# A change to a kernel

A Trainium2 kernel in raw Bass. Each change is traced through the code before it is run; then its result is given, and at the end why.

## The inputs

From the reference program:

~~~python
kernel_name = 'mk_seq_preln_d1_jaxref_r8_7ce3b1'
~~~

The reference program's inputs, by name, type and shape:

~~~text
L0_attn_x: float32 [4, 1024, 128]
L0_attn_Wqkv: float32 [128, 384]
L0_attn_Wout: float32 [128, 128]
L0_ffn_group_centroids: float32 [8, 128]
L0_ffn_expert_centroids: float32 [32, 128]
L0_ffn_bias: float32 [32]
L0_ffn_wg: float32 [32, 128, 256]
L0_ffn_wu: float32 [32, 128, 256]
L0_ffn_wd: float32 [32, 256, 128]
L0_ffn_sg: float32 [128, 256]
L0_ffn_su: float32 [128, 256]
L0_ffn_sd: float32 [256, 128]
~~~

## The kernel

This version passes the check below. Parts that the changes do not touch are left out, as marked.

~~~python
from collections import namedtuple
from contextlib import ExitStack
import concourse.bass as bass
from concourse import mybir
F32 = mybir.dt.float32
F32R = mybir.dt.float32r
BF16 = mybir.dt.bfloat16
U32 = mybir.dt.uint32
ALU = mybir.AluOpType
ACT = mybir.ActivationFunctionType
AX = mybir.AxisListType
P = 128
H, DH, WIN = 16, 8, 64
HALF = DH // 2
STRIP = 64
NS = P // STRIP
NG = H // NS
Q_PARTS = (0, 1, 2, 0, 1, 0)
K_PARTS = (0, 0, 0, 1, 1, 2)
PEN_ROW = len(Q_PARTS) * DH
PW = 2 * P
NX = 4
NU = PW // P * H // 4
NEG = -1e30
NE, NGR, TOPG, TOPK = 32, 8, 4, 4
# ... lines 26 to 31 left out
def constants(N, T):
# ... lines 33 to 35 left out
    theta = (1.0 / np.float32(10000.0) ** (np.arange(HALF, dtype=np.float32) / np.float32(HALF))).astype(np.float32)
    freq = (np.arange(T).astype(np.float32)[None, :] * theta[p % HALF][:, None]).astype(np.float32)
    sign = np.where(p % DH < HALF, -1.0, 1.0)[:, None]
    kb = np.arange(P)[None, :]
    head_rows = np.zeros((P, NG), np.float32)
    for s in range(NS):
        for part in range(2):
            head_rows[STRIP * s + part * NG:STRIP * s + (part + 1) * NG] = np.eye(NG)
    fields = {
        "ident": np.eye(P),
        "before": (p[:, None] < p[None, :]),
# ... lines 47 to 53 stand in the diff
        "limit": np.tile((np.arange(NE) + 1) * cap, (P, 1)),
        "pair": ((p[:, None, None] * (N // P) + np.arange(N // P)[None, :, None]) * TOPK + np.arange(TOPK)).reshape(P, -1),
        "cos": np.cos(freq),
        "sin": np.sin(freq) * sign,
    }
    at, where = 0, {}
# ... lines 60 to 62 left out
    return np.concatenate([np.asarray(a, np.float32) for a in fields.values()], 1), where, cap
def block_kernel(nc, x, w_qkv, w_out, group_c, expert_c, bias, w_g, w_u, w_d, s_g, s_u, s_d, const, out, where, cap):
    BT, T, D = x.shape
    N = BT * T
    NT = N // P
    NP = N // PW
    NSLOT = NE * cap
    ST = cap // P
    ROW = D + 2
    OOB = float(1 << 20)
    QK_SCALE = float(DH) ** -0.5
    CH = cap // 2
    TAB = where["cos"][0]
    SHARED_EARLY = 2
    NR = 16
# ... lines 78 to 84 stand in the diff
    slots_d = nc.dram_tensor("expert_slots", [NSLOT, ROW], F32, kind="Internal").ap()
    pairs_d = nc.dram_tensor("pair_results", [N * TOPK, D], F32, kind="Internal").ap()
    qk_d = nc.dram_tensor("rotated_parts", [D, 6, N], BF16, kind="Internal").ap()
    slots_v = slots_d.rearrange("(e p j) c -> e p (j c)", p=P, j=ST)
    pairs_v = pairs_d.rearrange("(p t k) d -> t p (k d)", p=P, k=TOPK)
    with ExitStack() as ctx:
        def sb(name, shape, dt=F32, stack=None):
            return (stack or ctx).enter_context(nc.sbuf_tensor(name, shape, dt))
        def sem(name):
            return ctx.enter_context(nc.semaphore(name))
        bank = [ctx.enter_context(nc.psum_tensor(f"bank{i}", [P, 512], F32)) for i in range(8)]
# ... lines 96 to 99 left out
        def field(name):
            at, n = where[name]
            return cst[:, at:at + n]
        ident = field("ident")
        numbers = field("numbers")
        pair = field("pair")
        wqkv = sb("wqkv", [P, 3 * D])
        wsw = sb("wsw", [P, 2 * D])
# ... lines 108 to 114 stand in the diff
        mT = sb("mT", [P, PW], BF16)
        cent = sb("cent", [NGR + NE, D])
        cent_sq = sb("cent_sq", [NGR + NE, D])
# ... lines 118 to 134 left out
        r1 = sb("r1", [P, 2, PW])
        parts = sb("parts", [P, 3, 2, PW], BF16)
# ... lines 137 to 139 left out
        pvT = sb("pvT", [P, 2, 512])
# ... lines 141 to 145 left out
        es = sb("es", [P, 2, NE])
# ... lines 147 to 159 left out
        marks = sb("marks", [P, 2, 3, NE], BF16)
# ... lines 161 to 170 left out
        fill = sb("fill", [P, ST, ROW])
        zero = sb("zero", [P, TOPK * D])
# ... lines 173 to 175 left out
        with ExitStack() as attention_only:
            qS = sb("qS", [P, NX, NG, PW], BF16, attention_only)
            kS = sb("kS", [P, NX, NG, WIN + PW], BF16, attention_only)
            pt = sb("pt", [P, NU, 512], F32, attention_only)
            vals = sb("vals", [P, 2, 2, 2, H, 32], F32, attention_only)
# ... lines 181 to 184 left out
        yout = sb("yout", [P, 2, ST, D])
        rload = sb("rload", [P, NR, TOPK, D])
        results = [rload[:, 2 * c:2 * c + 2] for c in range(NR // 2)]
# ... lines 188 to 194 stand in the diff
        xgT_done xgT_hi xgT_lo wgu_hi wgu_lo gu_done h_act h_mul down_done y_evac ypair_ready yidx_ready half_sum comb_step stored""".split()
        S = namedtuple("Semaphores", names)(*[sem(n) for n in names])
        strips = [sem(f"strips{b}") for b in range(NX)]
# ... lines 198 to 203 left out
        def wait(eng, s, value):
            if not (isinstance(value, int) and value < 1):
                eng.wait_ge(s, value)
        def hold(eng):
            eng.nop(nofuse=True)
# ... lines 209 to 230 left out
        def _(sp):
            sp.dma_start(x_all[:, 0:4, :], x_v[:, 0:4, :]).then_inc(S.x_first, 16)
            sp.dma_start(cst[:, :], const[:, 0:TAB]).then_inc(S.const_loaded, 16)
            sp.dma_start(tabs[:, :, :], const[:, TAB:TAB + 2 * T].rearrange("p (w t) -> p w t", w=2))\
              .then_inc(S.tab_loaded, 16)
            sp.wait_ge(S.wqkv_loaded, 16)
            sp.dma_start(x_all[:, 4:NT, :], x_v[:, 4:NT, :]).then_inc(S.x_loaded, 16)
            def load_wgu(e, c):
                sp.dma_start(wgu[:, c, 0], w_g[e]).then_inc(wgu_arrived[c], 16)
                sp.dma_start(wgu[:, c, 1], w_u[e]).then_inc(wgu_arrived[c], 16)
            def load_wdn(e, c):
# ... lines 242 to 258 stand in the diff
                lead = WIN if m % NX else 0
                sp.wait_ge(S.split_hi, m + 1)
                sp.wait_ge(S.split_mid, m + 1)
                sp.wait_ge(S.split_lo, m + 1)
                sp.dma_start(qk_d[:, :, cols], parts[:, :, :, :].rearrange("p a w t -> p (a w) t"))\
                  .then_inc(S.qk_written, 16)
                wait(sp, S.p2_scores, NU * (m - NX + 1))
                sp.wait_ge(S.qk_written, 16 * (m + 1))
                for s in range(NS):
                    for r in range(len(Q_PARTS)):
                        rows = slice(STRIP * s + DH * r, STRIP * s + DH * (r + 1))
                        sp.dma_start(qS[rows, m % NX, :, :], by_strip[s, 2 * Q_PARTS[r], :, :, cols])\
                          .then_inc(strips[m % NX], 16)
# ... lines 272 to 280 stand in the diff
                if m == NX:
                    sp.dma_start(sgw[:, :], s_g).then_inc(S.w_loaded, 16)
                    sp.dma_start(suw[:, :], s_u).then_inc(S.w_loaded, 16)
                    sp.dma_start(sdw[:, :, :], s_d.rearrange("(c p) n -> p c n", c=2)).then_inc(S.w_loaded, 16)
# ... lines 285 to 287 left out
            for b in range(NB):
                sp.wait_ge(dispatched[b], 16 * 2 * TOPK * len(range(b, NP, NB)))
            for e in range(2):
                load_slots(e, e)
            def reload(e, c):
                sp.wait_ge(S.xgT_done, 2 * (e - 1))
                sp.wait_ge(S.ypair_ready, e - 1)
                load_slots(e, c)
                sp.wait_ge(S.wgu_lo, e - 1)
                load_wgu(e, c)
            def reload_down(e, c):
                sp.wait_ge(S.down_done, e - 1)
# ... lines 300 to 308 left out
            for b in range(2):
                sp.wait_ge(y_sent[b], 16 * ST * (NE // 2))
            sp.wait_ge(S.zeroed, 16 * NZERO)
            pairs_in = pairs_d.rearrange("(p t k) d -> p t (k d)", p=P, k=TOPK)
            def load_results(q):
                c = q % (NR // 2)
                sp.dma_start(results[c].rearrange("p t k d -> p (t k d)"),
# ... lines 316 to 318 left out
            for q in range(NR // 2, NT // 2):
                sp.wait_ge(S.comb_step, CSTEPS * (q - NR // 2 + 1))
                load_results(q)
        @block.gpsimd
# ... lines 323 to 328 stand in the diff
            g.memset(zero[:, :], 0.0).then_inc(S.zero_done, 1)
            g.memset(xT_all[:, 0:WIN], 0.0).then_inc(S.fills, 1)
            g.memset(mp[:, :, :, :], 0.0).then_inc(S.fills, 1)
            def step(n, f, p, s, w, r, z):
                y = z - 1 if z is not None else NP - 1 if n is None and f is None and r is None else None
                if z == 0:
                    y = None
                def dispatch(m, j, k):
                    g.indirect_dma_start(
                        out=slots_d, out_offset=bass.IndirectOffsetOnAxis(ap=sidx[:, m % NB, j, k:k + 1], axis=0),
                        in_=xfe[:, m % NB, j, k, :], in_offset=None, bounds_check=NSLOT - 1,
                        oob_is_err=False).then_inc(dispatched[m % NB], 16)
                def paced(maxima_done):
# ... lines 342 to 349 stand in the diff
                        pool.wait_ge(S.cent_len, 1)
                    g.tensor_tensor(pn[:, n % 2], ve1[:, :], mhalf[:, 0:2], ALU.pow).then_inc(S.n_pow, 1)
                if n == 0:
                    pool.wait_ge(S.cent_sum, 1)
                    g.tensor_scalar(cent_n[:, 1:2], cent_n[:, 0:1], 1e-24, None, ALU.max).then_inc(S.cent_len, 1)
# ... lines 355 to 365 stand in the diff
                    if f is not None:
                        pool.wait_ge(S.rope_sum, f + 1)
                        hold(pool)
                    dispatch(y, 1, 3)
                if z is not None:
                    if z == 0:
                        pool.wait_ge(S.filled, 16 * NFILL)
                    pool.wait_ge(S.xf_copied, 3 * z + 3)
                    pool.wait_ge(S.xf_ready, 2 * z + 2)
                    pool.wait_ge(S.gate_done, 2 * z + 2)
                    pool.wait_ge(S.slot_ready, z + 1)
# ... lines 377 to 394 stand in the diff
                for c in range(2):
                    e = 2 * i + c
                    pool.wait_ge(S.yidx_ready, e + 1)
                    for j in range(ST):
                        pool.wait_ge(S.y_evac, ST * e + (j + 1))
                        hold(pool)
# ... lines 401 to 405 left out
        def _(act):
# ... lines 407 to 410 left out
            act.dma_start(wout[:, :], w_out).then_inc(S.attn_w_loaded, 16)
            act.dma_start(bias_b[:, :], bias.rearrange("(o e) -> o e", o=1).broadcast_to([P, NE]))\
               .then_inc(S.attn_w_loaded, 16)
# ... lines 414 to 422 stand in the diff
                        wait(act, S.pv_done, 2 * (s - 1) + (j + 1))
                        for st in range(NS):
                            u = 4 * j + NS * c + st
                            act.wait_ge(S.p2_scores, NU * s + (u + 1))
                            a.activation(pt[:, u], bank[2 + st][:, :], ACT.Exp, scale=QK_SCALE).then_inc(S.exp_done, 1)
                def values_out(j):
                    if s is not None:
# ... lines 430 to 438 stand in the diff
                    wait(act, S.gate_done, 2 * z)
                    for j in range(2):
                        a.activation(ex4[:, j], ed4[:, j], ACT.Exp, accum_out=exs[:, j:j + 1]).then_inc(S.gate_exp, 1)
                exponentials(0, 1)
                if w is not None:
                    act.wait_ge(S.oT_done, w + 1)
                    a.copy(oT[:, :], bank[7][:, 0:PW]).then_inc(S.oT_evac, 1)
                if f is not None:
# ... lines 447 to 452 stand in the diff
                        a.copy(xfe[:, r % NB, j, 1:TOPK, 0:D],
                               xfe[:, r % NB, j, 0:1, 0:D].broadcast_to([P, TOPK - 1, D])).then_inc(S.xf_copied, 1)
                    a.copy(xfe[:, r % NB, :, :, D:D + 1],
# ... lines 456 to 458 left out
                if r is not None:
                    act.wait_ge(S.xfT_done, r + 1)
                    a.copy(xfT_all[:, r * PW:(r + 1) * PW], bank[5][:, 0:PW]).then_inc(S.xfT_evac, 1)
                exponentials(1, 0)
# ... lines 463 to 469 stand in the diff
                    a.copy(vals[:, b, :, 1, :, 0:DH], new).then_inc(S.v_evac, 1)
                    a.copy(vals[WIN:P, b, :, 0, :, 0:DH], new[0:WIN]).then_inc(S.v_evac, 1)
                    a.copy(vals[0:WIN, b, 1, 0, :, 0:DH], new[WIN:P, 0]).then_inc(S.v_evac, 1)
# ... lines 473 to 481 stand in the diff
                    act.wait_ge(S.mT_done, p + 1)
                    wait(act, S.p2_scores, NU * p)
                    a.copy(mT[:, :], bank[7][:, :].bitcast(BF16)[:, 0:PW]).then_inc(S.mT_evac, 1)
# ... lines 485 to 492 left out
            def expert_step(en, e, ed):
# ... lines 494 to 498 left out
                if en is not None:
                    act.wait_ge(wgu_arrived[en.b], 32 * (en.half + 1))
                    wait(act, S.gu_done, 8 * (en.n - 1))
                    a.copy(wgu_parts[:, en.b, 0], wgu[:, en.b]).then_inc(S.wgu_hi, 1)
# ... lines 503 to 505 left out
                if ed is not None:
                    act.wait_ge(S.down_done, ed.n + 1)
                    wait(act, y_sent[ed.b], 16 * ST * ed.half)
# ... lines 509 to 522 left out
        def _(pe):
            mm = nc.tensor.matmul
            pe.wait_ge(S.const_loaded, 16)
            pe.wait_ge(S.wqkv_loaded, 16)
# ... lines 527 to 532 stand in the diff
                    for st in range(NS):
                        rows = slice(STRIP * st, STRIP * (st + 1))
                        for hb in range(2):
                            mm(bank[st][hb * WIN:(hb + 1) * WIN, :].rearrange("p (c j) -> p c j", c=4),
                               ident_b[rows, rows], maskq_b[rows, :].unsqueeze(1).broadcast_to([STRIP, 4, P]),
                               start=True, stop=False, skip_group_check=True)
                    for i in range(4):
                        for st in range(NS):
                            rows = slice(STRIP * st, STRIP * (st + 1))
                            for hb in range(2):
                                at = j * P + hb * WIN
                                last = mm(bank[st][hb * WIN:(hb + 1) * WIN, i * P:(i + 1) * P],
                                          qS[rows, p % NX, 4 * c + i, at:at + WIN],
                                          kS[rows, p % NX, 4 * c + i, at:at + P],
                                          start=False, stop=(i == 3), skip_group_check=True)
                            if i == 3:
# ... lines 549 to 554 stand in the diff
                    for st in range(NS):
                        rows = slice(STRIP * st, STRIP * (st + 1))
                        mm(bank[2 + st][:, :].rearrange("p (c j) -> p c j", c=4), maskq_b[rows, :],
                           eye2_b[rows, :].unsqueeze(1).broadcast_to([STRIP, 4, P]),
                           start=True, stop=False, skip_group_check=True)
                    for i in range(4):
                        for st in range(NS):
                            rows = slice(STRIP * st, STRIP * (st + 1))
                            mm(bank[2 + st][:, i * P:(i + 1) * P], pick[rows, 4 * c + i, :], mT[rows, j * P:(j + 1) * P],
                               start=False, stop=False, skip_group_check=True)
                    for i in range(4):
                        for hb in range(2):
                            for st in range(NS):
                                rows = slice(STRIP * st, STRIP * (st + 1))
                                at = j * P + hb * WIN
                                last = mm(bank[2 + st][:, i * P + hb * WIN:i * P + (hb + 1) * WIN],
                                          kS[rows, s % NX, 4 * c + i, at:at + P],
                                          qS[rows, s % NX, 4 * c + i, at:at + WIN], start=False,
                                          stop=(i == 3 and hb == 1), skip_group_check=True)
                                if i == 3 and hb == 1:
                                    last.then_inc(S.p2_scores, 1)
                def weighted_values(j, c):
                    pe.wait_ge(S.exp_done, NU * s + 4 * j + NS * (c + 1))
                    if c == 0:
                        wait(pe, S.pv_evac, 2 * s + j)
                        wait(pe, S.onorm, 2 * s)
                    for i in range(0, 4, 2):
                        for hb in range(2):
                            for ii in (i, i + 1):
                                for st in range(NS):
                                    h = NS * (4 * c + ii) + st
                                    at = ii * P + hb * WIN
                                    to = h // 4 * P + hb * WIN
                                    last = mm(bank[6][32 * (h % 4):32 * (h % 4 + 1), to:to + WIN],
                                              vals[:, s % 2, j, hb, h, :], pt[:, 4 * j + NS * c + st, at:at + WIN],
# ... lines 590 to 607 stand in the diff
                    wait(pe, S.rope_s, f)
# ... lines 609 to 630 stand in the diff
                    if z is not None:
                        pe.wait_ge(S.pos_read, z + 1)
                    if s is not None:
                        pe.wait_ge(S.v_evac, 3 * s + 3)
                    wait(pe, S.rope_c, f)
                    cols = xT_all[:, WIN + f * PW:WIN + (f + 1) * PW]
                    for c in range(2):
                        last = mm(bank[4][:, c * PW:(c + 1) * PW], wqkv[:, c * D:(c + 1) * D], cols, start=True, stop=True)
                    last.then_inc(S.proj_done, 1)
                    for c in range(2):
                        last = mm(bank[5][:, c * PW:(c + 1) * PW], wsw[:, c * D:(c + 1) * D], cols, start=True, stop=True)
                    last.then_inc(S.proj_done, 1)
                    if f == 0:
# ... lines 644 to 657 stand in the diff
                    pe.wait_ge(S.onorm, 2 * w + 2)
                    for j in range(2):
                        last = nc.tensor.transpose(bank[7][:, j * P:(j + 1) * P], on[:, j], ident)
                    last.then_inc(S.oT_done, 1)
                if s is not None:
                    pe.wait_ge(S.v_evac, 3 * s + 3)
                    wait(pe, S.v_prev, s)
                    weighted_values(0, 0)
                    weighted_values(0, 1)
                if p is not None:
                    first_scores(1, 0)
                if w is not None:
                    pe.wait_ge(S.oT_evac, w + 1)
                    for j in range(2):
                        last = mm(bank[7][:, PW + j * D:PW + (j + 1) * D], oT[:, j * P:(j + 1) * P], wout[:, :],
                                  start=True, stop=True)
                    last.then_inc(S.wout_done, 1)
                if r is not None:
# ... lines 676 to 680 left out
                    for j in range(2):
                        last = nc.tensor.transpose(bank[5][:, j * P:(j + 1) * P], xfe[:, r % NB, j, 0, 0:D], ident)
                    last.then_inc(S.xfT_done, 1)
                if s is not None:
                    second_scores(1, 0)
                if p is not None:
                    if f is not None:
                        pe.wait_ge(S.rope_c, f + 1)
                    if z is not None:
                        pe.wait_ge(S.pos_read, z + 1)
                    wait(pe, S.v_evac, 3 * p)
                    for j in range(2):
                        at = WIN + p * PW + j * P
                        last = mm(bank[4][:, j * D:(j + 1) * D], xT_all[:, at:at + P], wqkv[:, 2 * D:3 * D],
                                  start=True, stop=True)
                    last.then_inc(S.v_done, 1)
                if p is not None:
                    first_scores(1, 1)
                if r is not None:
                    pe.wait_ge(S.xfT_evac, r + 1)
                    for j in range(2):
                        at = PW + j * (NGR + NE)
                        last = mm(bank[5][:, at:at + NGR + NE], xfT_all[:, r * PW + j * P:r * PW + (j + 1) * P],
                                  centT[:, :], start=True, stop=True)
                    last.then_inc(S.router_done, 1)
# ... lines 706 to 709 left out
                if p is not None:
# ... lines 711 to 713 left out
                    for j in range(2):
                        last = nc.tensor.transpose(bank[7][:, :].bitcast(BF16)[:, j * P:(j + 1) * P],
# ... lines 716 to 725 left out
            def shared_step(m, md):
# ... lines 727 to 735 left out
                if md is not None:
                    pe.wait_ge(S.sh_mul, 2 * md.n + 2)
                    wait(pe, S.sh_added, md.n - 1)
                    for j in range(4):
                        for h in range(2):
                            last = mm(bank[4 + md.b][:, j * D:(j + 1) * D], sact[:, md.b, h, j * P:(j + 1) * P],
                                      sdw[:, h, :], start=(h == 0), stop=(h == 1))
                    last.then_inc(S.sh_down, 1)
            shared_steps(shared_step, 0, SHARED_EARLY)
            pe.wait_ge(S.sh_added, SHARED_EARLY)
            def expert_step(en, e, ed):
                def gate_up(ch):
                    for h in range(2):
                        for w in range(2):
                            wait(pe, (S.h_act, S.h_mul)[w],
                                 4 * e.n + (2 * ch + h - 1) if not isinstance(e.n, int) or e.n else 2 * ch + h - 1)
                            for wp, xp in ((0, 0), (0, 1), (1, 0)):
                                last = mm(bank[2 + 2 * w + h][:, 0:CH],
# ... lines 754 to 756 left out
                            last.then_inc(S.gu_done, 1)
# ... lines 758 to 770 left out
                if ed is not None:
                    pe.wait_ge(wdn_arrived[ed.b], 16 * (ed.half + 1))
                    pe.wait_ge(S.h_mul, 4 * ed.n + 4)
                    wait(pe, S.y_evac, ST * ed.n)
                    for j in range(ST):
                        for h in range(2):
                            last = mm(bank[6 + j // 4][:, j % 4 * D:(j % 4 + 1) * D],
                                      hact[:, ed.b, h, j * P:(j + 1) * P], wdn[:, ed.b, h, :],
                                      start=(h == 0), stop=(h == 1))
                    last.then_inc(S.down_done, 1)
# ... lines 781 to 783 left out
            pe.wait_ge(S.h_act, 4 * NE)
            pe.wait_ge(S.h_mul, 4 * NE)
            shared_steps(shared_step, SHARED_EARLY, N // 512)
# ... lines 787 to 793 stand in the diff
                row = lambda t: x_all[:, t, :]
                by_group = lambda ap: ap.rearrange("p j (g e) -> p j g e", g=NGR)
                by_head = lambda bk: bk[:, :].rearrange("p (h d) -> p h d", h=H)
                def first_stats():
# ... lines 798 to 801 left out
                    for j in range(2):
                        dve.wait_ge(S.ln1, 6 * n + 1 + j)
                        hold(dve)
# ... lines 805 to 809 left out
                def first_norm():
                    dve.wait_ge(S.n_pow, n + 1)
                    wait(dve, S.xnT_done, n)
                    for j in range(2):
                        v.tensor_scalar(xn[:, j], row(2 * n + j), mv1[:, n % 2, j, 0:1], pn[:, n % 2, j:j + 1],
                                        ALU.subtract, ALU.mult).then_inc(S.xn_ready, 1)
                def maxima(j, c):
                    for st in range(NS):
                        u = 4 * j + NS * c + st
                        dve.wait_ge(S.p1_scores, NU * p + (u + 1))
                        v.tensor_reduce(mx[:, j, st, 4 * c:4 * c + 4], bank[st][:, :].rearrange("p (c j) -> p c j", c=4),
                                        AX.X, ALU.max).then_inc(S.p1_reduced, 1)
                top = mx[:, :, :, :].rearrange("p j s g -> p (j s) g")
                minus_part = lambda part: mp[:, :, :, part * NG:(part + 1) * NG].rearrange("p j s g -> p (j s) g")
                def minus():
# ... lines 825 to 831 stand in the diff
                                           ALU.subtract).then_inc(S.negm, 1)
                def rotate():
                    at = f % NX * PW
                    if f == 0:
                        dve.wait_ge(S.tab_loaded, 16)
                    for q, (t, bk, done) in enumerate(((ta, bank[4], S.rope_c), (tb, bank[5], S.rope_s))):
                        dve.wait_ge(S.proj_done, 2 * f + 1 + q)
                        v.tensor_tensor(t[:, :, :], bk[:, :].rearrange("p (c t) -> p c t", c=2),
                                        tabs[:, q:q + 1, at:at + PW].broadcast_to([P, 2, PW]), ALU.mult).then_inc(done, 1)
# ... lines 841 to 844 left out
                def rest():
                    dve.wait_ge(S.split_hi, f + 1)
                    wait(dve, S.split_mid, f)
                    v.tensor_tensor(r1[:, :, :], rr[:, :, :], parts[:, 0], ALU.subtract).then_inc(S.split_rest, 1)
                def low():
                    dve.wait_ge(S.split_mid, f + 1)
                    v.tensor_tensor(parts[:, 2], r1[:, :, :], parts[:, 1], ALU.subtract).then_inc(S.split_lo, 1)
                def normalise():
                    for j in range(2):
                        dve.wait_ge(S.pvT_done, 2 * w + j + 1)
                        v.reciprocal(rec[:, j], by_head(bank[7 - j])[:, :, DH]).then_inc(S.recip, 1)
                    wait(dve, S.oT_done, w)
                    for j in range(2):
                        dve.wait_ge(S.recip, 2 * w + j + 1)
                        v.tensor_tensor(on[:, j].rearrange("p (h d) -> p h d", h=H), by_head(bank[7 - j])[:, :, 0:DH],
                                        rec[:, j].unsqueeze(2).broadcast_to([P, H, DH]), ALU.mult).then_inc(S.onorm, 1)
                def add_attention():
                    dve.wait_ge(S.wout_done, w + 1)
                    xs = x_all[:, 2 * w:2 * w + 2, :]
                    v.tensor_tensor(xs, xs, bank[7][:, PW:2 * PW].rearrange("p (j d) -> p j d", j=2), ALU.add)\
                     .then_inc(S.x1_ready, 1)
                def second_stats():
                    dve.wait_ge(S.x1_ready, w + 1)
                    for j in range(2):
                        hold(dve)
                        v.bn_stats(st2[:, j], row(2 * w + j)).then_inc(S.ln2, 1)
                    for j in range(2):
                        dve.wait_ge(S.ln2, 8 * w + 1 + j)
                        hold(dve)
                        v.bn_aggr(mv2[:, w % 2, j], st2[:, j]).then_inc(S.ln2, 1)
                def lengths():
                    var = mv2[:, w % 2, :, 1]
                    dve.wait_ge(S.ln2, 8 * w + 4)
                    wait(dve, S.w_pow, w)
                    v.tensor_scalar(pin[:, 0], var, EPS, None, ALU.add).then_inc(S.ln2, 1)
                    dve.wait_ge(S.ln2, 8 * w + 5)
                    v.reciprocal(ve[:, 0], pin[:, 0]).then_inc(S.ln2, 1)
# ... lines 882 to 885 left out
                def second_norm():
# ... lines 887 to 927 left out
                def experts():
                    dve.wait_ge(S.route, 16 * r + 10)
                    for j in range(2):
                        hold(dve)
                        v.max(em8[:, j], es[:, j]).then_inc(S.route, 1)
                    for j in range(2):
                        dve.wait_ge(S.route, 16 * r + 11 + j)
                        hold(dve)
                        v.max_index(ei8[:, j], em8[:, j], es[:, j]).then_inc(S.route, 1)
# ... lines 937 to 939 left out
                def mark():
# ... lines 941 to 945 left out
                    wait(dve, S.pos_done, r - 1)
                    with nc.allow_low_precision("marks are 0 or 1"):
                        v.tensor_reduce(marks[:, r % 2, 1:3], oh[:, :, :, :].rearrange("p j k e -> p j e k"), AX.X, ALU.add)\
                         .then_inc(S.sel_ready, 1)
                def totals():
                    dve.wait_ge(S.sel_ready, r + 1)
                    wait(dve, S.acc_ready, r)
                    wait(dve, S.pos_done, r)
                    with nc.allow_low_precision("whole numbers under 256"):
                        v.tensor_reduce(marks[:, 1 - r % 2, 0], marks[:, r % 2].rearrange("p a e -> p e a"), AX.X, ALU.add)\
                         .then_inc(S.acc_ready, 1)
                def places():
                    dve.wait_ge(S.pos_done, z + 1)
                    both = bank[4][:, 0:2 * NE].rearrange("p (j e) -> p j e", j=2)
# ... lines 960 to 962 left out
                    v.scalar_tensor_tensor(place[:, :, :], over[:, :, :], OOB, both, ALU.mult, ALU.add)\
                     .then_inc(S.pos_read, 1)
                def chosen():
                    dve.wait_ge(S.pos_read, z + 1)
                    v.tensor_tensor(ohp[:, :, :, :], oh[:, :, :, :],
                                    place[:, :, :].unsqueeze(2).broadcast_to([P, 2, TOPK, NE]), ALU.mult).then_inc(S.slots, 1)
# ... lines 969 to 974 left out
                def gates():
# ... lines 976 to 978 left out
                    v.tensor_tensor(xfe[:, z % NB, :, :, D + 1], ex4[:, :, :],
                                    exr[:, :].unsqueeze(2).broadcast_to([P, 2, TOPK]), ALU.mult).then_inc(S.gate_done, 1)
                def at(m, operation, *args):
# ... lines 982 to 1010 stand in the diff
                    into = wsw[:, :].rearrange("p (m c i) -> p m c i", c=2, i=HALF)
                    given = wqkv[:, 0:2 * D].rearrange("p (m c i) -> p m c i", c=2, i=HALF)
# ... lines 1013 to 1015 left out
                    dve.wait_ge(S.strip_zero, 1)
                    v.tensor_copy(kS[:, 0, :, 0:WIN], field("pen").unsqueeze(2).broadcast_to([P, NG, WIN]))\
                     .then_inc(S.strip_pen, 1)
                if f == 0:
                    for copy in (v.tensor_copy(ident_b[:, :], ident),
                                 v.tensor_copy(before_b[:, :], field("before")),
# ... lines 1022 to 1024 left out
                        copy.then_inc(S.casts, 1)
# ... lines 1026 to 1028 left out
                    v.tensor_copy(centT[:, :], bank[0][:, 0:NGR + NE]).then_inc(S.centT_evac, 1)
# ... lines 1030 to 1122 left out
~~~

## The check

Each version is built for the chip and then run in the instruction-level simulator with its race detector on. The run must end, and the outputs must be finite and agree with the reference within bounds. A version can fail by a data race, a semaphore race, a deadlock, NaN or inf, wrong values, a read of memory that it has not written, or a refusal by the build. The simulator fills memory that was never written with NaN and refuses most reads of bytes that still belong to an earlier tile. The race detector takes semaphore waits and drains, with what follows from them, as order. Queue order serves between TensorE's matmuls and transposes, except in the row-tile case below; on another engine it does not order a compute instruction's write after an earlier compute instruction's read, whatever the distance. It also counts as data races, when nothing orders them, two engines on one PSUM bank and 32-partition quadrant, reads included; two matmuls from different row tiles of one tiling mode into one bank and quadrant; and two Pool instructions in which different Q7 cores both read or both write the same 16 partitions, the cores being counted from each operand's start partition. A wait on an engine's compute instruction covers its earlier compute instructions. Most reads of SBUF or PSUM bytes last written under another tensor's name are refused, padding included.

## Change 1, to the kernel above

~~~diff
--- before.py
+++ after.py
@@ -47,7 +47,7 @@
         "maskq": np.where((kb > p[:, None] % WIN) & (kb <= p[:, None] % WIN + WIN), 0.0, NEG),
         "eye2": (kb % WIN == p[:, None] % WIN),
         "head_rows": head_rows,
-        "one": (p % STRIP == PEN_ROW)[:, None],
+        "zero": np.zeros((P, 1)),
         "pen": np.where(p % STRIP == PEN_ROW, NEG, 0.0)[:, None],
         "numbers": np.tile(np.arange(NE), (P, 1)),
         "first": np.tile(np.arange(NE) * (cap // P), (P, 1)),
@@ -78,7 +78,7 @@
     CSTEPS = 2
     NB = 3
     NZERO = NT
-    NFILL = NE
+    NFILL = 8
     assert D == P and cap % P == 0 and NT % 2 == 0 and H * DH == D and T % PW == 0 and T // PW == NX
     x_v = x.rearrange("b (t p) d -> p (b t) d", p=P)
     out_v = out.rearrange("b (t p) d -> p (b t) d", p=P)
@@ -108,7 +108,8 @@
         wout = sb("wout", [P, D])
         ident_b = sb("ident_b", [P, P], BF16)
         before_b = sb("before_b", [P, P], BF16)
-        ones_b = sb("ones_b", [P, P], BF16)
+        ones_wide = sb("ones_wide", [P, PW], BF16)
+        ones_b = ones_wide[:, 0:P]
         maskq_b = sb("maskq_b", [P, P], BF16)
         eye2_b = sb("eye2_b", [P, P], BF16)
         pick = sb("pick", [P, NG, P], BF16)
@@ -188,7 +189,7 @@
         names = """const_loaded tab_loaded x_first x_loaded wqkv_loaded attn_w_loaded w_loaded cent_loaded fill_done zero_done
         filled zeroed cent_sum cent_len cent_unit centT_done centT_evac casts pick_cast fills swapped strip_ones strip_zero
         strip_pen ln1 n_pow xn_ready xnT_done xnT_evac proj_done rope_c rope_s rope_sum split_hi split_rest split_mid split_lo
-        qk_written v_done v_evac v_prev p1_scores p1_reduced negm mT_done mT_evac
+        qk_written v_done v_evac v_prev vals_zero p1_scores p1_reduced negm mT_done mT_evac
         p2_scores exp_done pv_done pv_evac pvT_done recip onorm oT_done oT_evac wout_done x1_ready ln2 w_pow xf_ready xf_copied
         xfT_done xfT_evac router_done sc_ready route gate_exp gate_done sel_ready acc_ready pos_done
         pos_read slots slot_ready sh_gu sh_act sh_mul sh_down sh_added
@@ -242,17 +243,16 @@
                 sp.dma_start(wdn[:, c], w_d[e].rearrange("(h p) n -> p h n", p=P)).then_inc(wdn_arrived[c], 16)
             def load_slots(e, c):
                 sp.dma_start(xg[:, c].rearrange("p j c -> p (j c)"), slots_v[e]).then_inc(xg_arrived[c], 16)
-            def fill_slots(es):
-                for e in es:
-                    sp.dma_start(slots_v[e], fill[:, :, :].rearrange("p j c -> p (j c)")).then_inc(S.filled, 16)
             def zero_pairs(ts):
                 for t in ts:
                     sp.dma_start(pairs_v[t], zero[:, :]).then_inc(S.zeroed, 16)
             by_strip = qk_d.rearrange("(g s d) a t -> s a d g t", s=NS, d=DH)
-            sp.wait_ge(S.fill_done, 3)
-            fill_slots(range(8))
-            sp.wait_ge(S.strip_ones, 1)
-            sp.wait_ge(S.strip_zero, 1)
+            sp.wait_ge(S.strip_zero, 2)
+            sp.wait_ge(S.casts, 1)
+            for s in range(NS):
+                at = STRIP * s + PEN_ROW
+                sp.dma_start(qS[at:at + 1].rearrange("p x g t -> p (x g) t"),
+                             ones_wide[at:at + 1, :].unsqueeze(1).broadcast_to([1, NX * NG, PW])).then_inc(S.strip_ones, 16)
             sp.wait_ge(S.strip_pen, 1)
             for m in range(NP):
                 cols = slice(m * PW, (m + 1) * PW)
@@ -272,9 +272,7 @@
                         sp.dma_start(kS[rows, m % NX, :, WIN - lead:WIN + PW],
                                      by_strip[s, 2 * K_PARTS[r] + 1, :, :, m * PW - lead:(m + 1) * PW])\
                           .then_inc(strips[m % NX], 16)
-                if m < 3:
-                    fill_slots(range(8 + 8 * m, 16 + 8 * m))
-                elif m < 11:
+                if 3 <= m < 11:
                     if m == 3:
                         sp.wait_ge(S.zero_done, 1)
                     zero_pairs(range(4 * (m - 3), 4 * (m - 2)))
@@ -323,6 +321,7 @@
         def _(pool):
             g = nc.gpsimd
             g.memset(mhalf[:, :], -0.5).then_inc(S.cent_len, 1)
+            g.memset(qS[:, :, :, :].rearrange("p x g t -> p (x g t)").bitcast(F32), 0.0).then_inc(S.strip_zero, 1)
             g.memset(fill[:, :, 0:D], 0.0).then_inc(S.fill_done, 1)
             g.memset(fill[:, :, D:D + 1], OOB).then_inc(S.fill_done, 1)
             g.memset(fill[:, :, D + 1:ROW], 0.0).then_inc(S.fill_done, 1)
@@ -342,8 +341,6 @@
                     if p is not None:
                         pool.wait_ge(S.p1_reduced, NU * p + maxima_done)
                         hold(pool)
-                if y is not None:
-                    dispatch(y, 1, 0)
                 if n is not None:
                     pool.wait_ge(S.ln1, 6 * n + 6)
                     if n == 0:
@@ -355,11 +352,14 @@
                     pool.wait_ge(S.cent_len, 2)
                     g.tensor_tensor(cent_n[:, 2:3], cent_n[:, 1:2], mhalf[0:NGR + NE, 0:1], ALU.pow)\
                      .then_inc(S.cent_len, 1)
-                    g.memset(vals[:, :, :, :, :, :], 0.0).then_inc(S.fills, 1)
-                    pool.wait_ge(S.fills, 3)
+                    pool.wait_ge(S.vals_zero, 1)
                     g.memset(vals[:, :, :, :, :, DH:DH + 1], 1.0).then_inc(S.fills, 1)
                 if y is not None:
                     paced(2)
+                    dispatch(y, 1, 0)
+                    if z is not None:
+                        pool.wait_ge(S.pos_read, z + 1)
+                        hold(pool)
                     dispatch(y, 1, 1)
                     paced(4)
                     dispatch(y, 1, 2)
@@ -377,18 +377,20 @@
                     hold(pool)
                     paced(6)
                     dispatch(z, 0, 0)
+                    if w is not None:
+                        pool.wait_ge(S.ln2, 8 * w + 4)
+                        hold(pool)
+                    dispatch(z, 0, 1)
+                    if n is not None:
+                        pool.wait_ge(S.xn_ready, 2 * n + 2)
+                        hold(pool)
+                    dispatch(z, 0, 2)
+                    paced(8)
+                    dispatch(z, 0, 3)
                 if w is not None:
                     pool.wait_ge(S.ln2, 8 * w + 8)
                     g.tensor_tensor(pout[:, w % 2], pin[:, :, :], mhalf[:, :].rearrange("p (a j) -> p a j", a=2), ALU.pow)\
                      .then_inc(S.w_pow, 1)
-                if z is not None:
-                    dispatch(z, 0, 1)
-                    paced(8)
-                    dispatch(z, 0, 2)
-                    if f is not None:
-                        pool.wait_ge(S.split_lo, f + 1)
-                        hold(pool)
-                    dispatch(z, 0, 3)
             attention_steps(step)
             pool.wait_ge(S.zeroed, 16 * NZERO)
             with pool.Fori(0, NE // 2) as i:
@@ -414,9 +416,14 @@
             act.wait_ge(S.cent_loaded, 32)
             a.activation(cent_sq[:, :], cent[:, :], ACT.Square, accum_out=cent_n[:, 0:1]).then_inc(S.cent_sum, 1)
             act.wait_ge(S.const_loaded, 16)
-            a.copy(qS[:, :, :, :].rearrange("p x g t -> p (x g t)"),
-                   field("one").broadcast_to([P, NX * NG * PW])).then_inc(S.strip_ones, 1)
-            a.copy(pick[:, :, :], field("head_rows").unsqueeze(2).broadcast_to([P, NG, P])).then_inc(S.pick_cast, 1)
+            a.copy(vals[:, :, :, :, :, :].rearrange("p x j b h c -> p (x j b h c)"),
+                   field("zero").broadcast_to([P, 2 * 2 * 2 * H * 32])).then_inc(S.vals_zero, 1)
+            def fill_slots(i):
+                per = NE // NFILL
+                act.dma_start(slots_v[i * per:(i + 1) * per].rearrange("e p c -> p e c"),
+                              fill[:, :, :].rearrange("p j c -> p (j c)").unsqueeze(1)
+                              .broadcast_to([P, per, ST * ROW])).then_inc(S.filled, 16)
+            act.wait_ge(S.fill_done, 3)
             def step(n, f, p, s, w, r, z):
                 def exponentials(j, c):
                     if s is not None:
@@ -430,9 +437,15 @@
                         act.wait_ge(S.pv_done, 2 * s + (j + 1))
                         wait(act, S.pvT_done, 2 * s - 1 + j)
                         a.copy(pvT[:, j], bank[6][:, :]).then_inc(S.pv_evac, 1)
+                def middle():
+                    if f is not None:
+                        act.wait_ge(S.split_rest, f + 1)
+                        a.copy(parts[:, 1], r1[:, :, :]).then_inc(S.split_mid, 1)
                 if f is not None:
                     act.wait_ge(S.xnT_done, f + 1)
                     a.copy(xT_all[:, WIN + f * PW:WIN + (f + 1) * PW], bank[5][:, 0:PW]).then_inc(S.xnT_evac, 1)
+                if f is not None and f < 3:
+                    fill_slots(3 * f)
                 exponentials(0, 0)
                 if z is not None:
                     act.wait_ge(S.route, 16 * z + 15)
@@ -447,6 +460,10 @@
                     act.wait_ge(S.rope_sum, f + 1)
                     wait(act, S.qk_written, 16 * f)
                     a.copy(parts[:, 0], rr[:, :, :]).then_inc(S.split_hi, 1)
+                if f is not None and f < 3:
+                    fill_slots(3 * f + 1)
+                if s is None:
+                    middle()
                 if r is not None:
                     act.wait_ge(S.xf_ready, 2 * r + 2)
                     for j in range(2):
@@ -463,7 +480,8 @@
                 if p is not None:
                     act.wait_ge(S.v_done, p + 1)
                     if p == 0:
-                        act.wait_ge(S.fills, 4)
+                        act.wait_ge(S.vals_zero, 1)
+                        act.wait_ge(S.fills, 3)
                     wait(act, S.pv_done, 2 * (p - 1))
                     new = bank[4][:, 0:PW].rearrange("p (j h d) -> p j h d", j=2, h=H)
                     b = p % 2
@@ -473,9 +491,12 @@
                     if p:
                         act.wait_ge(S.v_evac, 3 * p)
                         a.copy(vals[0:WIN, b, 0, 0, :, 0:DH], vals[WIN:P, 1 - b, 1, 1, :, 0:DH]).then_inc(S.v_prev, 1)
-                if f is not None:
-                    act.wait_ge(S.split_rest, f + 1)
-                    a.copy(parts[:, 1], r1[:, :, :]).then_inc(S.split_mid, 1)
+                if s is not None:
+                    middle()
+                if f == 1:
+                    a.copy(pick[:, :, :], field("head_rows").unsqueeze(2).broadcast_to([P, NG, P])).then_inc(S.pick_cast, 1)
+                if f is not None and f < 2:
+                    fill_slots(3 * f + 2)
                 exponentials(1, 1)
                 values_out(1)
                 if p is not None:
@@ -527,6 +548,12 @@
             def step(n, f, p, s, w, r, z):
                 def first_scores(j, c):
                     u = NU * p + 4 * j + NS * c
+                    if u == 0:
+                        pe.wait_ge(S.casts, 6)
+                        pe.wait_ge(S.centT_evac, 1)
+                        pe.wait_ge(S.strip_ones, 16 * NS)
+                        pe.wait_ge(S.strip_zero, 2)
+                        pe.wait_ge(S.strip_pen, 1)
                     if u == NU * p:
                         pe.wait_ge(strips[p % NX], 16 * 2 * NS * len(Q_PARTS) * (p // NX + 1))
                     wait(pe, S.p1_reduced, u)
@@ -549,6 +576,10 @@
                                 last.then_inc(S.p1_scores, 1)
                 def second_scores(j, c):
                     u = NU * s + 4 * j + NS * c
+                    if u == 0:
+                        pe.wait_ge(S.pick_cast, 1)
+                        pe.wait_ge(S.fills, 3)
+                        pe.wait_ge(S.attn_w_loaded, 16 * 2)
                     if u == NU * s:
                         pe.wait_ge(S.mT_evac, s + 1)
                     wait(pe, S.exp_done, u)
@@ -590,18 +621,7 @@
                                               start=True, stop=True)
                     if c == 1:
                         last.then_inc(S.pv_done, 1)
-                if p is not None:
-                    first_scores(0, 0)
-                if w is not None:
-                    pe.wait_ge(S.pv_evac, 2 * w + 2)
-                    pe.wait_ge(S.mT_evac, min(w + 2, NP))
-                    wait(pe, S.x1_ready, w)
-                    for j in range(2):
-                        for q in range(4):
-                            last = nc.tensor.transpose(bank[7 - j][:, q * P:(q + 1) * P], pvT[:, j, q * P:(q + 1) * P],
-                                                       ident)
-                        last.then_inc(S.pvT_done, 1)
-                if f is not None:
+                def norm_turned():
                     pe.wait_ge(S.xn_ready, 2 * f + 2)
                     if z is not None:
                         pe.wait_ge(S.sc_ready, 2 * z + 2)
@@ -609,22 +629,7 @@
                     for j in range(2):
                         last = nc.tensor.transpose(bank[5][:, j * P:(j + 1) * P], xn[:, j], ident)
                     last.then_inc(S.xnT_done, 1)
-                if z is not None:
-                    pe.wait_ge(S.sel_ready, z + 1)
-                    wait(pe, S.acc_ready, z)
-                    pe.wait_ge(S.v_evac, 3 * min(z + 4, NP))
-                    both = bank[4][:, 0:2 * NE].rearrange("p (j e) -> p j e", j=2)
-                    m = marks[:, z % 2]
-                    mm(both, before_b[:, :], m[:, 1:3], start=True, stop=False, skip_group_check=True)
-                    mm(both, ones_b[:, :], m[:, 0:1].broadcast_to([P, 2, NE]), start=False, stop=False,
-                       skip_group_check=True)
-                    mm(both[:, 1], ones_b[:, :], m[:, 1], start=False, stop=True, skip_group_check=True)\
-                      .then_inc(S.pos_done, 1)
-                if s is not None:
-                    second_scores(0, 0)
-                if p is not None:
-                    first_scores(0, 1)
-                if f is not None:
+                def projection():
                     pe.wait_ge(S.xnT_evac, f + 1)
                     if f == 0:
                         pe.wait_ge(S.swapped, 2)
@@ -644,14 +649,39 @@
                         pe.wait_ge(S.cent_unit, 1)
                         nc.tensor.transpose(bank[0][:, 0:NGR + NE], cent_sq[:, :], ident[0:NGR + NE, 0:NGR + NE])\
                           .then_inc(S.centT_done, 1)
-                        pe.wait_ge(S.casts, 6)
-                        pe.wait_ge(S.pick_cast, 1)
-                        pe.wait_ge(S.centT_evac, 1)
-                        pe.wait_ge(S.fills, 4)
-                        pe.wait_ge(S.attn_w_loaded, 16 * 2)
-                        pe.wait_ge(S.strip_ones, 1)
-                        pe.wait_ge(S.strip_zero, 1)
-                        pe.wait_ge(S.strip_pen, 1)
+                if f is not None and s is None:
+                    norm_turned()
+                    projection()
+                if p is not None:
+                    first_scores(0, 0)
+                if w is not None:
+                    pe.wait_ge(S.pv_evac, 2 * w + 2)
+                    pe.wait_ge(S.mT_evac, min(w + 2, NP))
+                    wait(pe, S.x1_ready, w)
+                    for j in range(2):
+                        for q in range(4):
+                            last = nc.tensor.transpose(bank[7 - j][:, q * P:(q + 1) * P], pvT[:, j, q * P:(q + 1) * P],
+                                                       ident)
+                        last.then_inc(S.pvT_done, 1)
+                if f is not None and s is not None:
+                    norm_turned()
+                if s is not None:
+                    second_scores(0, 0)
+                if z is not None:
+                    pe.wait_ge(S.sel_ready, z + 1)
+                    wait(pe, S.acc_ready, z)
+                    pe.wait_ge(S.v_evac, 3 * min(z + 4, NP))
+                    both = bank[4][:, 0:2 * NE].rearrange("p (j e) -> p j e", j=2)
+                    m = marks[:, z % 2]
+                    mm(both, before_b[:, :], m[:, 1:3], start=True, stop=False, skip_group_check=True)
+                    mm(both, ones_b, m[:, 0:1].broadcast_to([P, 2, NE]), start=False, stop=False,
+                       skip_group_check=True)
+                    mm(both[:, 1], ones_b, m[:, 1], start=False, stop=True, skip_group_check=True)\
+                      .then_inc(S.pos_done, 1)
+                if p is not None:
+                    first_scores(0, 1)
+                if f is not None and s is not None:
+                    projection()
                 if s is not None:
                     second_scores(0, 1)
                 if w is not None:
@@ -787,7 +817,7 @@
         @block.vector
         def _(dve):
             v = nc.vector
-            v.memset(ones_b[:, :], 1.0).then_inc(S.casts, 1)
+            v.memset(ones_wide[:, :], 1.0).then_inc(S.casts, 1)
             v.memset(kS[:, :, :, :], 0.0).then_inc(S.strip_zero, 1)
             dve.wait_ge(S.x_first, 16)
             def step(n, f, p, s, w, r, z):
@@ -825,7 +855,7 @@
                     dve.wait_ge(S.p1_reduced, NU * (p + 1))
                     wait(dve, S.mT_done, p)
                     if p == 0:
-                        dve.wait_ge(S.fills, 4)
+                        dve.wait_ge(S.fills, 3)
                     v.tensor_scalar(minus_part(0), top, -1.0, None, ALU.mult).then_inc(S.negm, 1)
                     dve.wait_ge(S.negm, 2 * p + 1)
                     v.scalar_tensor_tensor(minus_part(1), top, -1.0, minus_part(0), ALU.mult,
@@ -982,29 +1012,38 @@
                     if m is not None:
                         operation(*args)
                 at(n, first_stats)
+                if s is None:
+                    at(f, rotate)
+                    at(f, rest)
+                    at(n, first_norm)
+                    at(f, low)
                 at(p, maxima, 0, 0)
                 at(w, normalise)
                 at(z, places)
                 at(z, chosen)
-                at(z, gates)
                 at(z, slot_numbers)
                 at(p, maxima, 0, 1)
-                at(f, rotate)
+                if s is not None:
+                    at(f, rotate)
+                at(z, gates)
                 at(p, maxima, 1, 0)
-                at(f, rest)
+                if s is not None:
+                    at(f, rest)
                 at(w, add_attention)
                 at(w, second_stats)
                 at(r, scores)
                 at(r, groups)
-                at(n, first_norm)
+                if s is not None:
+                    at(n, first_norm)
                 at(p, maxima, 1, 1)
                 at(p, minus)
                 at(w, lengths)
                 at(r, masked)
-                at(f, low)
-                at(w, second_norm)
                 at(r, experts)
                 at(r, mark)
+                if s is not None:
+                    at(f, low)
+                at(w, second_norm)
                 at(r, totals)
                 if n == 0:
                     dve.wait_ge(S.wqkv_loaded, 16)
~~~

### Trace

1. The diff, in order.
- `"one"` becomes `"zero"`, still one column. `NFILL` goes from 32 to 8.
- `ones_wide` [P,256] BF16 replaces `ones_b`, which becomes a slice of it.
- Semaphore `vals_zero` is new.
- SP: slot fills leave the queue. Two DMAs write row `PEN_ROW` of each qS strip and increment `strip_ones`. SP waits for `strip_zero` 2 and `casts` 1.
- Pool: memset of qS increments `strip_zero`. The vals zeroing leaves Pool, so `fills` now ends at 3. Dispatches are re-paced.
- ACT: vals zeroing, the 8 fills, `middle()`, a later `pick` cast.
- PE: start-up waits move into `first_scores` and `second_scores`. `norm_turned` and `projection` become functions, run early while s is None. The marks matmuls move after `second_scores(0, 0)`.
- DVE: memset of `ones_wide`, and a new order for `rotate`, `rest`, `first_norm`, `low`, `gates`, `second_norm`.

2. Constants and vals. `field("zero").broadcast_to([P, 2 * 2 * 2 * H * 32])` is 4096 wide, and vals per partition is 2·2·2·16·32 = 4096. ACT waits for `const_loaded` first. Pool waits for `vals_zero` before writing 1.0 at column DH. ACT's value copies wait for `fills` 3, and so does PE at s = 0. `fills` is incremented by xT_all, mp and the vals column, three in all, each from Pool. The bytes are ordered.

3. Are all slots filled once? per = 32/8 = 4. Calls at f = 0 are 0, 1, 2; at f = 1 they are 3, 4, 5; at f = 2 they are 6, 7. That is 0..7, each once. Destination and source are both [128, 4, ST*ROW]. ACT waits for `fill_done` 3, all from Pool. Pool's first dispatch at z = 0 waits for `16 * NFILL` = 128, which is eight DMAs of 16. This agrees.

4. qS contents. Pool writes 4·8·256 BF16 elements, 4096 words as F32 per partition, all zero. SP then waits for `strip_zero` 2 and writes rows 48 and 112 with ones from `ones_wide`, shape [1, 32, 256] on both sides. `casts` 1 comes from the first DVE memset, the one of `ones_wide`. PE waits for `strip_ones` 16·2 = 32, `strip_zero` 2 and `strip_pen`. The data DMAs write rows 0..47 and 64..111 and are issued after SP's wait. Rows 49..63 are zero in both qS and kS. Values hold.

5. Who increments `strip_zero`, and who waits? Before, the printed increment was DVE's kS memset. Now there are two:
`g.memset(qS...).then_inc(S.strip_zero, 1)` on Pool, and `v.memset(kS[:, :, :, :], 0.0).then_inc(S.strip_zero, 1)` on DVE.
SP and PE wait for 2, the total, so either arrival order is fine. DVE, however, still has, outside the diff,
`dve.wait_ge(S.strip_zero, 1)` followed by `v.tensor_copy(kS[:, 0, :, 0:WIN], field("pen")...)`.
That threshold was meant for the kS memset. Pool writes 4096 words after a small memset; DVE writes 256 and then 10240 elements. The Trainium skill's VectorE page gives one cycle per element for a memset, so DVE takes over 10 µs. Pool may well increment first, and value 1 can then stand for the qS memset alone. Nothing orders Pool's increment with this wait, and no other printed wait on DVE orders Pool's memset before it.

6. Does this also become a data race on kS? DVE's memset must be complete before the `tensor_copy`. `first_stats` runs earlier in the same n = 0 step and has `dve.wait_ge(S.ln1, 6 * n + 1 + j)`. The increments are in left-out lines; if they are on DVE's own bn_stats, that wait covers the memset queued before. The bytes are then probably ordered, and what remains is the semaphore: whether a wait at 1 can be met by either of the two increments.

7. Deadlock at start-up. For s None, PE runs `norm_turned`, `projection`, then `first_scores(0, 0)`. DVE runs `rotate`, `rest`, `first_norm`, `low` before maxima. ACT runs the hi copy, then `middle()`. `rest` needs `split_hi`, `middle` needs `split_rest`, `low` needs `split_mid`: a chain without a cycle. The `pick` cast is at f = 1. The waits `min(w + 2, NP)` and `min(z + 4, NP)` fit s = p−1 and w = p−2, so s = 0 comes no earlier than f = 1.

8. Reuse under the new DVE order. `rest` writes r1 after `low` of f−1 read it: `split_hi` f+1 follows `qk_written` 16f, whose DMA waited for `split_lo` f. `rotate` f follows `xn_ready` 2f+2, raised by `first_norm` after the previous `rotate` and `rest` in both branches. The order closes.

9. PSUM. Marks go to bank 4 after `v_evac`; `projection` then waits for `pos_read` z+1, `v_evac` 3s+3 and `rope_c` f. With s None there is no earlier value matmul. Bank 5 has `rope_s` f and `sc_ready` 2z+2. Bank 0's centroid transpose is followed by `centT_evac` before the first scores. No conflict.

10. Pool pacing. `pos_read` z+1 needs the marks, which need nothing later from Pool. `ln2` 8w+4 comes from `second_stats`; `xn_ready` 2n+2 needs `n_pow`, issued earlier in the same Pool step. `paced(8)` then precedes the w power, and DVE reaches `maxima(1, 1)` before `second_norm` needs `w_pow`. No cycle.

11. Weighing. Everything but `strip_zero` closes on the printed lines. The DVE wait at 1 can now be met by Pool's qS memset as well as by the kS memset, and Pool's increment is unordered with it, on every schedule. A data race on kS ranks second, since the `ln1` wait likely orders those bytes. The doubt is whether the detector accepts the wait because DVE's own increment is already ordered before it. The forecast is a semaphore race on `strip_zero`.

Verdict before the run: it fails with a semaphore race (chance of passing: 32 in 100).

### Result

The version passed the check.

## Why change 1 passed

A near version deadlocked:

~~~text
DeadlockException: Deadlock detected!
simulate(): machine quiescent with 55 timeline(s) still parked — deadlock:
  core 0 I-122: parked on SemWait { wait: SyncWait { sync_type: semaphore, id: 135, ant_name: Some("split_mid"), wait_mode: sem_ge_imm, wait_value: Some(3), wait_reg: None }, receive_overhead_ns: 0 }
  core 0 I-1548: parked on SemWait { wait: SyncWait { sync_type: semaphore, id: 138, ant_name: Some("v_done"), wait_mode: sem_ge_imm, wait_value: Some(1), wait_reg: None }, receive_overhead_ns: 4 }
[cut]
~~~

From that version to this one:

~~~diff
--- before.py
+++ after.py
@@ -438,4 +438,8 @@
                         wait(act, S.pvT_done, 2 * s - 1 + j)
                         a.copy(pvT[:, j], bank[6][:, :]).then_inc(S.pv_evac, 1)
+                def middle():
+                    if f is not None:
+                        act.wait_ge(S.split_rest, f + 1)
+                        a.copy(parts[:, 1], r1[:, :, :]).then_inc(S.split_mid, 1)
                 if f is not None:
                     act.wait_ge(S.xnT_done, f + 1)
@@ -459,4 +463,6 @@
                 if f is not None and f < 3:
                     fill_slots(3 * f + 1)
+                if s is None:
+                    middle()
                 if r is not None:
                     act.wait_ge(S.xf_ready, 2 * r + 2)
@@ -486,7 +492,6 @@
                         act.wait_ge(S.v_evac, 3 * p)
                         a.copy(vals[0:WIN, b, 0, 0, :, 0:DH], vals[WIN:P, 1 - b, 1, 1, :, 0:DH]).then_inc(S.v_prev, 1)
-                if f is not None:
-                    act.wait_ge(S.split_rest, f + 1)
-                    a.copy(parts[:, 1], r1[:, :, :]).then_inc(S.split_mid, 1)
+                if s is not None:
+                    middle()
                 if f == 1:
                     a.copy(pick[:, :, :], field("head_rows").unsqueeze(2).broadcast_to([P, NG, P])).then_inc(S.pick_cast, 1)
~~~

The easiest break is the start-up order. While `s is None`, DVE runs `at(f, low)` before `at(p, maxima, 0, 0)`, and `low` waits `dve.wait_ge(S.split_mid, f + 1)`. So ACT must make the middle copy without needing anything that follows those maxima. `if s is None: middle()` does this. It stands ahead of the value copies, whose `act.wait_ge(S.v_done, p + 1)` needs PE to pass `first_scores(0, 1)`, which at p = 0 waits for `p1_reduced` 2 from DVE's maxima.

The near version had the middle copy only after the value copies. Its message shows waits for `split_mid` 3 (f = 2 in DVE's `low`, or m = 2 on SP, since the engine is not named) and `v_done` 1 (p = 0). The second is likely ACT's, since ACT alone is printed waiting on it. The cycle is then: ACT waits for `v_done`, PE for `p1_reduced`, DVE in `low` for `split_mid`, and ACT's copy is queued behind its own wait. This rule comes from the code: a wait at the head of an engine's in-order queue holds back the increments behind it.

Once s exists, `low` follows `maxima(1, 1)`, so the late `middle()` closes no such loop.

On `strip_zero`, DVE's wait for 1 stands in the `n == 0` block after `first_norm`, which has already waited for `n_pow` 1. Pool queues that power after its qS memset, so Pool's increment is in by then. DVE's own kS memset stands earlier in DVE's queue, and the `ln1` waits, whose increments are in left-out lines, likely cover it.

On a chip. No chip run of this version is shown, and a pass in the simulator leaves that open.

The trace in hindsight. Step 5 went wrong: "no other printed wait on DVE orders Pool's memset before it". `first_norm` has `dve.wait_ge(S.n_pow, n + 1)` and runs in step 0 before the `n == 0` block. Pool's `ALU.pow` that raises `n_pow` stands after the qS memset, and the stated check says a wait on an engine's compute instruction covers its earlier compute instructions. The memset durations given there did not matter.

Step 6 called the kS race likely ordered, which agrees with the pass. Step 11 ranked it second; the passing version does not have it. Step 11's "Pool's increment is unordered with it, on every schedule" repeats the error of step 5.

Step 7 called the start-up "a chain without a cycle" from `split_hi`, `split_rest` and `split_mid` alone. It did place `middle()` after the hi copy, but it did not say that the value copies must come later, nor tie `v_done` to the maxima, so its conclusion was right with its reason incomplete. Its "no earlier than f = 1" is loose: the message puts f = 2 beside p = 0, hence s = 0 beside f = 3.

To carry over. When one engine's work is moved earlier in its queue, list the waits that stand ahead of its producer on the other engine and follow each back to the first. Before calling a low threshold on a shared semaphore a race, look for an earlier wait in that queue which already covers enough increments to reach it.
